# A change to a kernel

A Trainium2 kernel in Tile for eight cores. Each change is traced through the code before it is run; then its result is given, and at the end why.

## The inputs

From the reference program:

~~~python
kernel_name = 'mk_sandwich_d1_jaxref_r4_922294'
~~~

The reference program's inputs, by name, type and shape, before any split over the cores:

~~~text
L0_attn_x: bfloat16 [4, 2048, 256]
L0_attn_w_q: bfloat16 [256, 256]
L0_attn_w_k: bfloat16 [256, 256]
L0_attn_w_v: bfloat16 [256, 256]
L0_attn_w_o: bfloat16 [256, 256]
L0_attn_b_o: bfloat16 [256]
L0_ffn_gate_w: bfloat16 [8, 256]
L0_ffn_gate_b: bfloat16 [8]
L0_ffn_w1: bfloat16 [8, 512, 256]
L0_ffn_b1: bfloat16 [8, 512]
L0_ffn_w3: bfloat16 [8, 512, 256]
L0_ffn_b3: bfloat16 [8, 512]
L0_ffn_w2: bfloat16 [8, 256, 256]
L0_ffn_b2: bfloat16 [8, 256]
L0_ffn_sw1: bfloat16 [512, 256]
L0_ffn_sb1: bfloat16 [512]
L0_ffn_sw3: bfloat16 [512, 256]
L0_ffn_sb3: bfloat16 [512]
L0_ffn_sw2: bfloat16 [256, 256]
L0_ffn_sb2: bfloat16 [256]
~~~

## The kernel

This version passes the check below.

~~~python
from collections import deque
import numpy as np
import concourse.bass as bass
import concourse.tile as tile
from concourse import mybir
from concourse.kernels.custom_comms.mesh import tile_mesh_allgather_device
F32 = mybir.dt.float32
BF = mybir.dt.bfloat16
I32 = mybir.dt.int32
AF = mybir.ActivationFunctionType
OP = mybir.AluOpType
AX = mybir.AxisListType
D = 256
S = 2048
NQ = 1024
NE = 8
BIG = 3.0e38
ALL = [list(range(8))]
def input_shard_spec():
    e = ("core_a", "core_b", "hbm")
    return {
        "L0_attn_x": (("core_a", "core_b"), None, None),
        "L0_ffn_w1": (e, None, None),
        "L0_ffn_w3": (e, None, None),
        "L0_ffn_w2": (e, None, None),
        "L0_ffn_sw1": (e, None),
        "L0_ffn_sw3": (e, None),
        "L0_ffn_sw2": (e, None),
        "L0_ffn_b1": (e, None),
        "L0_ffn_b3": (e, None),
        "L0_ffn_sb1": (e,),
        "L0_ffn_sb3": (e,),
    }
def _key_tok(kt, c):
    p = np.arange(128)
    i = 64 * kt + (p % 64)
    return 2 * i + np.where(p < 64, c, 1 - c)
def _masks():
    m = np.zeros((2, 128, 192), np.float32)
    for c in range(2):
        k = _key_tok(2, c)[:, None]
        t = 2 * (128 + np.arange(64))[None, :] + c
        m[c, :, 0:64] = np.where(k <= t, BIG, 0.0)
        k = _key_tok(1, c)[:, None]
        t = 2 * np.arange(128)[None, :] + c
        m[c, :, 64:192] = np.where((k <= t) | ((k < 196) & (t < 196)), BIG, 0.0)
    return m
def _consts():
    c = np.zeros((128, 133), np.float32)
    c[:, 0:128] = np.eye(128)
    for j in range(4):
        c[32 * j + 16, 129 + j] = 1.0
        c[32 * j + 16, 128] = 1.0
    return c
def kernel(tc, ins, outs):
    nc = tc.nc
    nc_v, nc_s, nc_t, nc_g = nc.vector, nc.scalar, nc.tensor, nc.gpsimd
    x_in = ins["L0_attn_x"]
    out = outs[0]
    pid = nc.partition_id()
    par = pid % 2
    opar = 1 - par
    mask_d = nc.inline_tensor(_masks(), name="mask_c")
    const_d = nc.inline_tensor(_consts(), name="const_c")
    with tc.sbuf_pool(name="w", bufs=1) as wp, tc.sbuf_pool(name="mo", bufs=2) as mp, \
            tc.psum_pool(name="sc", bufs=2) as scp, tc.psum_pool(name="hp", bufs=2) as hp, \
            tc.psum_pool(name="yp", bufs=1) as yp, tc.psum_pool(name="vp", bufs=1) as vp:
        ppc = tc.sbuf_pool(name="pp", bufs=8)
        ppool = ppc.__enter__()
        tmpc = tc.sbuf_pool(name="tmp", bufs=1)
        tp = tmpc.__enter__()
        xv = x_in[0].rearrange("(k i two) d -> two i k d", i=64, two=2)
        def load_x(a):
            xk = mp.tile([128, 4, D], BF, name="xk")
            nc.sync.dma_start(xk[0:64], xv[bass.ds(par, 1), :, a:a + 4, :].rearrange("o i k d -> (o i) k d"))
            nc.sync.dma_start(xk[64:128], xv[bass.ds(opar, 1), :, a:a + 4, :].rearrange("o i k d -> (o i) k d"))
            return xk
        cst = wp.tile([128, 133], BF, name="cst")
        nc_g.dma_start(cst[:], const_d[:, :])
        xks = [load_x(0)]
        wn = tp.tile([128, 4, 2, D], BF, name="wn")
        for n, k in ((1, "w_k"), (0, "w_q"), (2, "w_v"), (3, "w_o")):
            nc.scalar.dma_start(wn[:, n], ins["L0_attn_" + k].rearrange("(a p) d -> p a d", p=128))
        en = tp.tile([128, 2, 4, D], BF, name="en")
        bcol = tp.tile([128, 2, 4, 1], BF, name="bcol")
        e2 = tp.tile([128, 2, D], BF, name="e2")
        sn = tp.tile([32, 2, 2, D], BF, name="sn")
        scol = tp.tile([32, 2, 2, 1], BF, name="scol")
        s2 = tp.tile([32, D], BF, name="s2")
        for n in range(2):
            k = ("1", "3")[n]
            ev_ = ins["L0_ffn_w" + k][0].rearrange("(a p two) d -> p two a d", p=128, two=2)
            nc.sync.dma_start(en[:, n].rearrange("p (q a) d -> p q a d", q=2), ev_)
        for n in range(2):
            k = ("1", "3")[n]
            bv_ = ins["L0_ffn_b" + k][0].rearrange("(a p two) -> p two a", p=128, two=2)
            nc.sync.dma_start(bcol[:, n].rearrange("p (q a) o -> p q a o", q=2), bv_[:, :, :, None])
            nc.sync.dma_start(sn[:, n], ins["L0_ffn_sw" + k].rearrange("(p two) d -> p two d", two=2))
            nc.sync.dma_start(scol[:, n], ins["L0_ffn_sb" + k].rearrange("(p two) -> p two", two=2)[:, :, None])
        nc.sync.dma_start(e2[:], ins["L0_ffn_w2"][0].rearrange("(a p) f -> p a f", p=128))
        nc.sync.dma_start(s2[:], ins["L0_ffn_sw2"][:, :])
        xks.append(load_x(4))
        xo = wp.tile([128, 8, D], BF, name="xo")
        xq = x_in[0].rearrange("(k i two) d -> two i k d", i=128, two=2)
        nc.sync.dma_start(xo[:], xq[bass.ds(par, 1)].rearrange("o i k d -> (o i) k d"))
        kone = wp.tile([128, 1], F32, name="kone")
        nc_v.tensor_copy(kone[:], cst[:, 128:129])
        msk = wp.tile([128, 192], BF, name="msk")
        nc_g.dma_start(msk[:], mask_d[bass.ds(par, 1), :, :].rearrange("o p f -> (o p) f"))
        ident = cst[:, 0:128]
        sel4 = cst[:, 129:133]
        gn = wp.tile([8, D], BF, name="gn")
        nc_g.dma_start(gn[:], ins["L0_ffn_gate_w"][:, :])
        gb = wp.tile([128, 8], F32, name="gb")
        nc_g.dma_start(gb[:], ins["L0_ffn_gate_b"][None, :].to_broadcast([128, 8]))
        b2n = wp.tile([9, D], BF, name="b2n")
        nc_g.dma_start(b2n[0:8], ins["L0_ffn_b2"][:, :])
        nc_g.dma_start(b2n[8:9], ins["L0_ffn_sb2"][None, :])
        def hb(shape, dt, name):
            return hp.tile(shape, dt, name=name, tag="h")
        def big(shape, dt, name):
            return scp.tile(shape, dt, name=name, tag="sc")
        ev = [0]
        def evac(o, i, bias=None):
            ev[0] += 1
            if ev[0] % 2 == 0:
                if bias is None:
                    nc_s.copy(o, i)
                else:
                    nc_s.activation(o, i, AF.Identity, bias=bias)
            else:
                if bias is None:
                    nc_v.tensor_copy(o, i)
                else:
                    nc_v.tensor_scalar(o, i, bias, None, OP.add)
        def rstd(v, n, tagp):
            y = mp.tile([128, n], F32, name=tagp + "y")
            ve = mp.tile([128, n], F32, name=tagp + "ve")
            t = mp.tile([128, n], F32, name=tagp + "t")
            nc_v.tensor_scalar(ve[:], v, 1e-5, None, OP.add)
            nc_v.tensor_scalar(y[:].bitcast(I32), ve[:].bitcast(I32), -0.5, 1597463007.0, OP.mult, OP.add)
            for _ in range(2):
                nc_v.scalar_tensor_tensor(t[:], y[:], -0.5, y[:], OP.mult, OP.mult)
                nc_v.tensor_tensor(t[:], t[:], ve[:], OP.mult)
                nc_v.scalar_tensor_tensor(y[:], t[:], 1.5, y[:], OP.add, OP.mult)
            return y
        def stats(srcs, tagp):
            n = len(srcs)
            bs = mp.tile([128, n, 6], F32, name=tagp + "bs")
            mv = mp.tile([128, n, 2], F32, name=tagp + "mv")
            for i, s_ in enumerate(srcs):
                nc_v.bn_stats(bs[:, i, :], s_)
                nc_v.bn_aggr(mv[:, i, :], bs[:, i, :])
            return mv, rstd(mv[:, :, 1], n, tagp)
        wqk = wp.tile([128, 2, 2, 512], BF, name="wqk")
        nc_g.memset(wqk[:], 0.0)
        wv = wp.tile([128, 2, D], BF, name="wv")
        wo = wp.tile([128, 4, D], BF, name="wo")
        won = tp.tile([128, 2, 16, 32], BF, name="won")
        nc_g.memset(won[:], 0.0)
        KT = wp.tile([128, 4, S], BF, name="KT")
        QT = wp.tile([128, 4, NQ], BF, name="QT")
        V = wp.tile([128, 16, 16, 32], BF, name="V")
        nc_g.memset(V[:, :, :, 16:32], 0.0)
        nc_g.memset(V[:, :, :, 16:17], 1.0)
        def prep_attn():
            for n in (1, 0, 2):
                ps = big([128, 2, 2, 128], BF, "wtp")
                for dk in range(2):
                    for a in range(2):
                        nc_t.transpose(ps[:, dk, a, :], wn[:, n, a, 128 * dk:128 * dk + 128], ident)
                if n < 2:
                    for dk in range(2):
                        evac(wqk[:, n, dk].rearrange("p (h m) -> p h m", m=32)[:, :, 0:16],
                             ps[:, dk].rearrange("p a (h m) -> p (a h) m", m=16))
                else:
                    evac(wv[:].rearrange("p a f -> p (a f)"), ps[:].rearrange("p k a f -> p (k a f)"))
        def prep_wo():
            nc_v.tensor_copy(won[:, :, :, 0:16], wn[:, 3].rearrange("p a (h m) -> p a h m", m=16))
            for b in range(2):
                ps = hb([128, 2, 2, 128], BF, "wtp2")
                for g in range(2):
                    for a in range(2):
                        nc_t.transpose(ps[:, g, a, :], won[:, a].rearrange("p h m -> p (h m)")[:, 128 * (2 * b + g):128 * (2 * b + g) + 128], ident)
                evac(wo[:, 2 * b:2 * b + 2].rearrange("p g o -> p (g o)"), ps[:].rearrange("p g a o -> p (g a o)"))
            nc.sync.dma_start(wo[16:17, 0, :], ins["L0_attn_b_o"][None, :])
        def stage(a):
            ps_ = big if a == 0 else hb
            if len(xks) <= a:
                xks.append(load_x(4 * a))
            xk = xks[a]
            mv, rs = stats([xk[:, i, :] for i in range(4)], "l1")
            yield
            xl = mp.tile([128, 4, D], BF, name="xl")
            for i in range(4):
                eng = nc_v if a == 0 or i % 2 else nc_g
                eng.tensor_scalar(xl[:, i], xk[:, i], mv[:, i, 0:1], rs[:, i:i + 1], OP.subtract, OP.mult)
            yield
            xT = mp.tile([128, 2, 512], BF, name="xT")
            ps = ps_([128, 2, 4, 128], BF, "xtp")
            for i in range(4):
                for dk in range(2):
                    nc_t.transpose(ps[:, dk, i, :], xl[:, i, 128 * dk:128 * dk + 128], ident)
            for dk in range(2):
                evac(xT[:, dk], ps[:, dk].rearrange("p u f -> p (u f)"))
            yield
            c0 = 512 * a
            xq_ = [xT[:, dk].rearrange("p (k f) -> p k f", f=128)[:, :, 0:64] for dk in range(2)]
            for g in range(4):
                ps = ps_([128, 512], F32, "kps")
                for dk in range(2):
                    nc_t.matmul(ps[:], wqk[:, 1, dk, 128 * g:128 * g + 128], xT[:, dk], start=dk == 0, stop=dk == 1)
                evac(KT[:, g, c0:c0 + 512], ps[:], kone[:, 0:1])
                if g % 2:
                    yield
            for g in range(0, 4, 2):
                ps = ps_([128, 2, 256], F32, "qps")
                for w in range(2):
                    for dk in range(2):
                        nc_t.matmul(ps[:, w], wqk[:, 0, dk, 128 * (g + w):128 * (g + w) + 128], xq_[dk], start=dk == 0, stop=dk == 1)
                evac(QT[:, g:g + 2, 256 * a:256 * a + 256], ps[:])
            yield
            for u in range(0, 4, 2):
                ps = ps_([128, 2, D], F32, "vps")
                for w in range(2):
                    for dk in range(2):
                        nc_t.matmul(ps[:, w], xT[:, dk, 128 * (u + w):128 * (u + w) + 128], wv[:, dk], start=dk == 0, stop=dk == 1)
                evac(V[:, 4 * a + u:4 * a + u + 2, :, 0:16], ps[:].rearrange("p w (h m) -> p w h m", m=16))
            yield
        WC = 2880
        mine = tp.tile([128, WC], BF, name="mine")
        wall = wp.tile([128, 8, WC], BF, name="wall")
        wsh = wp.tile([128, 2, 2, 2, 256], BF, name="wsh")
        gT = wp.tile([128, 2, 8], BF, name="gT")
        def prep_experts():
            ec0 = tp.tile([128, 2, 4], F32, name="ec0")
            nc_v.tensor_copy(ec0[:], en[:, :, :, 0])
            for n in range(2):
                for t in range(4):
                    nc_v.tensor_scalar(en[:, n, t], en[:, n, t], ec0[:, n, t:t + 1], None, OP.subtract)
            nc_v.tensor_copy(en[:, :, :, 0:1], bcol[:])
            sc0 = tp.tile([32, 2, 2], F32, name="sc0")
            nc_v.tensor_copy(sc0[:], sn[:, :, :, 0])
            for n in range(2):
                for q in range(2):
                    nc_v.tensor_scalar(sn[:, n, q], sn[:, n, q], sc0[:, n, q:q + 1], None, OP.subtract)
            nc_v.tensor_copy(sn[:, :, :, 0:1], scol[:])
            yield
            for n in range(2):
                for dk in range(2):
                    ps = hb([128, 4, 128], BF, "etp")
                    for t in range(4):
                        nc_t.transpose(ps[:, t], en[:, n, t, 128 * dk:128 * dk + 128], ident)
                    evac(mine[:, 1024 * n + 512 * dk:1024 * n + 512 * dk + 512], ps[:].rearrange("p t f -> p (t f)"))
            ps = hb([128, 2, 2, 128], BF, "etp2")
            for fk in range(2):
                for a in range(2):
                    nc_t.transpose(ps[:, fk, a], e2[:, a, 128 * fk:128 * fk + 128], ident)
            evac(mine[:, 2048:2560], ps[:].rearrange("p k a f -> p (k a f)"))
            ps = hb([128, 320], BF, "etp3")
            for n in range(2):
                for dk in range(2):
                    for q in range(2):
                        o_ = 128 * n + 64 * dk + 32 * q
                        nc_t.transpose(ps[:, o_:o_ + 32], sn[:, n, q, 128 * dk:128 * dk + 128], ident[0:32, 0:32])
            for fk in range(2):
                nc_t.transpose(ps[:, 256 + 32 * fk:256 + 32 * fk + 32], s2[:, 128 * fk:128 * fk + 128], ident[0:32, 0:32])
            evac(mine[:, 2560:2880], ps[:])
            yield
            tile_mesh_allgather_device(tc, wall[:], mine[:], "R p f -> S p R f", replica_groups=ALL)
        def prep_rest():
            ps = hb([128, 2, 8], BF, "gtp")
            for dk in range(2):
                nc_t.transpose(ps[:, dk], gn[:, 128 * dk:128 * dk + 128], ident[0:8, 0:8])
            nc_v.tensor_copy(gT[:], ps[:])
            for n in range(2):
                for dk in range(2):
                    for q in range(2):
                        o_ = 2560 + 128 * n + 64 * dk + 32 * q
                        nc_g.tensor_copy(wsh[:, n, dk, q].rearrange("p (r f) -> p r f", f=32), wall[:, :, o_:o_ + 32])
        def w13(e, n, dk, par_, half):
            if e < 8:
                o_ = 1024 * n + 512 * dk + 256 * par_ + 128 * half
                return wall[:, e, o_:o_ + 128]
            return wsh[:, n, dk, par_, 128 * half:128 * half + 128]
        def w2(e, fk):
            if e < 8:
                return wall[:, e, 2048 + 256 * fk:2048 + 256 * fk + 256]
            return wall[:, :, 2816 + 32 * fk:2816 + 32 * fk + 32]
        cw_d = nc.dram_tensor("cw_d", [4, 8, 256], BF)
        def post(c, ctx):
            q0, nq, T = 256 * c, 256, 2
            tail = c == 3
            at = hb([128, T, D], F32, "at")
            for t in range(T):
                for hg in range(4):
                    nc_t.matmul(at[:, t], ctx[hg][:, 128 * t:128 * t + 128], wo[:, hg], start=hg == 0, stop=hg == 3)
            mv, rs = stats([at[:, t] for t in range(T)], "l2")
            x1 = mp.tile([128, T, D], F32, name="x1")
            for t in range(T):
                nc_v.tensor_scalar(x1[:, t], at[:, t], mv[:, t, 0:1], rs[:, t:t + 1], OP.subtract, OP.mult)
            yield
            nc_v.tensor_tensor(x1[:], x1[:], xo[:, q0 // 128:q0 // 128 + T], OP.add)
            yield
            mv, rs = stats([x1[:, t] for t in range(T)], "l3")
            xt = mp.tile([128, T, D], BF, name="xt")
            for t in range(T):
                nc_v.tensor_scalar(xt[:, t], x1[:, t], mv[:, t, 0:1], rs[:, t:t + 1], OP.subtract, OP.mult)
            yield
            xtT = mp.tile([128, 2, nq], BF, name="xtT")
            ps = hb([128, 2, T, 128], BF, "xtps")
            for t in range(T):
                for dk in range(2):
                    nc_t.transpose(ps[:, dk, t], xt[:, t, 128 * dk:128 * dk + 128], ident)
            nc_v.tensor_copy(xtT[:].rearrange("p k f -> p (k f)"), ps[:].rearrange("p k t f -> p (k t f)"))
            yield
            lg = hb([128, T, 8], F32, "lg")
            for t in range(T):
                for dk in range(2):
                    nc_t.matmul(lg[:, t], xtT[:, dk, 128 * t:128 * t + 128], gT[:, dk], start=dk == 0, stop=dk == 1)
            nc_g.memset(xtT[0:1, 0, :], 1.0)
            mx = mp.tile([128, T, 1], F32, name="mx")
            pr = mp.tile([128, T, 8], F32, name="pr")
            bi = mp.tile([128, T, 8], F32, name="bi")
            m8 = mp.tile([128, T, 8], F32, name="m8")
            su = mp.tile([128, T, 1], F32, name="su")
            cwb = mp.tile([128, T, 9], BF, name="cwb")
            nc_g.memset(cwb[:, :, 8:9], 1.0)
            nc_v.tensor_reduce(out=mx[:, :, 0], in_=lg[:], axis=AX.X, op=OP.max)
            nc_v.tensor_tensor(pr[:], lg[:], mx[:].to_broadcast([128, T, 8]), OP.subtract)
            nc_s.activation(pr[:], pr[:], AF.Exp)
            nc_v.tensor_reduce(out=su[:, :, 0], in_=pr[:], axis=AX.X, op=OP.add)
            nc_v.reciprocal(su[:], su[:])
            nc_v.tensor_tensor(pr[:], pr[:], su[:].to_broadcast([128, T, 8]), OP.mult)
            nc_v.tensor_tensor(bi[:], pr[:], gb[:, None, :].to_broadcast([128, T, 8]), OP.add)
            for t in range(T):
                nc_v.max(m8[:, t], bi[:, t])
            nc_v.tensor_tensor(bi[:], bi[:], m8[:, :, 1:2].to_broadcast([128, T, 8]), OP.is_ge)
            nc_v.tensor_tensor(cwb[:, :, 0:8], bi[:], pr[:], OP.mult)
            yield
            cwT = mp.tile([9, nq], BF, name="cwT")
            ps = hb([9, T, 128], BF, "cwt")
            for t in range(T):
                nc_t.transpose(ps[:, t], cwb[:, t], ident)
            nc_v.tensor_copy(cwT[:], ps[:].rearrange("p t f -> p (t f)"))
            cwB = mp.tile([128, 8, nq], BF, name="cwB")
            cwH = mp.tile([8, nq], BF, name="cwH")
            nc_v.tensor_scalar(cwH[:], cwT[0:8, :], 0.5, None, OP.mult)
            nc.sync.dma_start(cw_d[c], cwH[:])
            nc.sync.dma_start(cwB[:], cw_d[c:c + 1].to_broadcast([128, 8, nq]))
            yield
            moeq.append(moe(c, x1, xtT, cwT, cwB))
        def moe(c, x1, xtT, cwT, cwB):
            q0, nq, T = 256 * c, 256, 2
            tail = c == 3
            y = yp.tile([128, T, D], F32, name="y", tag="y")
            for t in range(T):
                nc_t.matmul(y[:, t], cwT[:, 128 * t:128 * t + 128], b2n[:], start=t == 0, stop=False)
            def down(e, a_, last):
                for t in range(T):
                    for fk in range(2):
                        nc_t.matmul(y[:, t], a_[:, fk, 128 * t:128 * t + 128], w2(e, fk), start=False, stop=last and fk == 1 and t == 1)
            P_ = {}
            def front(n, e, half):
                if half == 0:
                    P_[e] = mp.tile([128, 2, 2, nq], BF, name="pe", bufs=3)
                if tail and n % 3:
                    hh = big([128, 2, 2, nq], F32, "hh")
                    h3, h1 = hh[:, 0], hh[:, 1]
                else:
                    h3, h1 = hb([128, 2, nq], F32, "h3")[:], hb([128, 2, nq], F32, "h1")[:]
                for q in range(2):
                    for dk in range(2):
                        nc_t.matmul(h3[:, q], w13(e, 1, dk, q, half), xtT[:, dk], start=dk == 0, stop=dk == 1)
                for q in range(2):
                    for dk in range(2):
                        nc_t.matmul(h1[:, q], w13(e, 0, dk, q, half), xtT[:, dk], start=dk == 0, stop=dk == 1)
                hs = mp.tile([128, 2, nq], BF, name="hs", bufs=3)
                nc_s.copy(hs[:], h3)
                nc_v.tensor_tensor(P_[e][:, :, half], h1, hs[:], OP.mult)
            def mid(e):
                pe = P_[e]
                nc_v.tensor_scalar(pe[:], pe[:], 7.0, None, OP.min)
                nc_v.tensor_scalar(pe[:, 1], pe[:, 1], -7.0, 1.0, OP.max, OP.add)
                nc_g.tensor_tensor(pe[:, 1], pe[:, 0], pe[:, 1], OP.mult)
            def gate(e):
                th = mp.tile([128, 2, nq], BF, name="th", bufs=3)
                nc_s.activation(th[:], P_[e][:, 0], AF.Tanh, scale=0.851)
                if e < 8 and tail:
                    nc_v.scalar_tensor_tensor(th[:], th[:], 1.0, cwB[:, e:e + 1, :].to_broadcast([128, 2, nq]), OP.add, OP.mult)
                else:
                    nc_v.tensor_scalar(th[:], th[:], 1.0, 0.5 if e == 8 else None, OP.add, OP.mult if e == 8 else OP.bypass)
                    if e < 8:
                        nc_g.tensor_tensor(th[:], th[:], cwB[:, e:e + 1, :].to_broadcast([128, 2, nq]), OP.mult)
                return th
            def act(e, th):
                aa = mp.tile([128, 2, nq], BF, name="aa", bufs=3)
                nc_v.tensor_tensor(aa[:], th[:], P_[e][:, 1], OP.mult)
                return aa
            order = (8, 0, 1, 2, 3, 4, 5, 6, 7)
            th = None
            dq = []
            for n, e in enumerate(order):
                p = order[n - 1] if n else None
                front(2 * n, e, 0)
                if n:
                    th = gate(p)
                if dq:
                    down(*dq.pop(0), False)
                yield
                if n:
                    dq.append((p, act(p, th)))
                front(2 * n + 1, e, 1)
                mid(e)
                yield
            th = gate(7)
            down(*dq.pop(0), False)
            if not tail:
                yield
            aa = act(7, th)
            if not tail:
                yield
            down(7, aa, True)
            mv, rs = stats([y[:, t] for t in range(T)], "l4")
            ln = mp.tile([128, T, D], F32, name="ln")
            for t in range(T):
                nc_v.tensor_scalar(ln[:, t], y[:, t], mv[:, t, 0:1], rs[:, t:t + 1], OP.subtract, OP.mult)
            ot = mp.tile([128, T, D], BF, name="ot")
            (nc_v if tail else nc_g).tensor_tensor(ot[:], ln[:], x1[:], OP.add)
            rx = rxp.tile([128, 8, T, D], BF, name="rx")
            tile_mesh_allgather_device(tc, rx[:], ot[:], "R p t f -> S p R t f", replica_groups=ALL)
            for b in range(4):
                for z in range(2):
                    ov = out[b].rearrange("(k p two) d -> two p k d", p=128, two=2)[z]
                    nc.sync.dma_start(ov[:, T * c:T * c + T], rx[:, 2 * b + z])
            yield
        slots = []
        for c in range(4):
            c0 = len(slots)
            if c == 0:
                slots.append((c, None, [(hg, 2, 128, 128, 128 * hg) for hg in range(4)]))
                slots.append((c, None, [(hg, 3, 192, 64, 64 * hg) for hg in range(4)]))
            for hg in range(4):
                for k in range(2 * c):
                    slots.append((c, hg, [(hg, 2 * k, 0, 256, 0), (hg, 2 * k + 1, 0, 256, 256)]))
                if c == 0:
                    slots.append((c, hg, [(hg, 0, 0, 256, 0), (hg, 1, 0, 256, 256)]))
                else:
                    slots.append((c, hg, [(hg, 4 * c, 0, 256, 256), (hg, 4 * c + 3, 192, 64, 0), (hg, 4 * c + 1, 64, 192, 64)]))
            if c > 0:
                slots.insert(c0 + 2, (c, None, [(hg, 4 * c + 2, 128, 128, 128 * hg) for hg in range(4)]))
        def mtt(ap, m):
            nc_v.tensor_tensor(ap, ap, m, OP.min)
        def mask(P, c, hg, blocks):
            if hg is None:
                w_ = blocks[0][3]
                for b in range(2):
                    v = P[:, b, 0:4 * w_].rearrange("p (g f) -> p g f", f=w_)[:, :, 0:64]
                    mtt(v, msk[:, None, 0:64].to_broadcast([128, 4, 64]))
            elif c == 0:
                mtt(P[:, :, 256:384], msk[:, None, 64:192].to_broadcast([128, 2, 128]))
            elif blocks[0][1] == 4 * c:
                mtt(P[:, :, 256:320], msk[:, None, 0:64].to_broadcast([128, 2, 64]))
                mtt(P[:, 0, 0:128].rearrange("p (g f) -> p g f", f=64), msk[:, None, 0:64].to_broadcast([128, 2, 64]))
                mtt(P[:, 1, 0:128].rearrange("p (g f) -> p g f", f=64), msk[:, None, 0:64].to_broadcast([128, 2, 64]))
        pvt = [None]
        ctxs = {}
        edge = {}
        def pv(c, hg, blocks, Ps):
            todo = [(b_, Ps) for b_ in blocks]
            first = blocks[0][1] == 0
            last = c == 0 or blocks[0][1] == 4 * c
            if first:
                pvt[0] = vp.tile([128, 256], F32, name="pv", tag="pv")
            if last:
                todo += [(b_, P_) for b_, P_ in edge[c] if b_[0] == hg]
            t = pvt[0]
            for n, ((_, kt, lo, w_, off), P_) in enumerate(todo):
                for j in range(4):
                    nc_t.matmul(t[32 * j:32 * j + 32, lo:256], V[:, kt, 4 * hg + j, :], P_[j // 2][:, j % 2, off:off + w_],
                                start=kt == 0, stop=last and n == len(todo) - 1)
            if last:
                cs = mp.tile([128, 256], BF, name="cs", bufs=3)
                nc_v.tensor_copy(cs[:], t[:])
                late.append((c, hg, cs))
        late, late2 = [], []
        def norm():
            while late2:
                c, hg, cs, rx_ = late2.pop(0)
                sb = hb([128, 256], F32, "sb")
                for t in range(2):
                    nc_t.matmul(sb[:, 128 * t:128 * t + 128], rx_[:, t], ident, start=True, stop=True)
                cn = mp.tile([128, 256], BF, name=f"cn{hg}")
                nc_v.tensor_tensor(cn[:], cs[:], sb[:], OP.mult)
                ctxs.setdefault(c, []).append(cn)
                if hg == 3:
                    postq.append(post(c, ctxs[c]))
            while late:
                c, hg, cs = late.pop(0)
                st_ = hb([128, 2, 4], F32, "st")
                for t in range(2):
                    nc_t.matmul(st_[:, t], cs[:, 128 * t:128 * t + 128], sel4, start=True, stop=True)
                rt = mp.tile([128, 2, 4, 1], F32, name="rt")
                nc_v.reciprocal(rt[:, :, :, 0], st_[:])
                rx_ = mp.tile([128, 2, 128], BF, name="rx_")
                nc_g.tensor_copy(rx_[:].rearrange("p t (j m) -> p t j m", m=32), rt[:].to_broadcast([128, 2, 4, 32]))
                late2.append((c, hg, cs, rx_))
        postq, moeq, stq = deque(), deque(), deque()
        def step(q, n=1):
            while n > 0 and q:
                if next(q[0], StopIteration) is StopIteration:
                    q.popleft()
                else:
                    n -= 1
            return n
        prep_attn()
        for _ in stage(0):
            pass
        for _ in prep_experts():
            pass
        prep_wo()
        tmpc.__exit__(None, None, None)
        rxc = tc.sbuf_pool(name="rx", bufs=2, reuse_waits="tile")
        rxp = rxc.__enter__()
        man = tc.manual_schedule(engines={mybir.EngineType.PE, mybir.EngineType.DVE, mybir.EngineType.Activation})
        man.__enter__()
        pend = []
        cur = -1
        stages = [stage(1), stage(2), stage(3)]
        stq.extend(stages)
        for i, (c, hg, blocks) in enumerate(slots):
            if c != cur:
                cur = c
                if c > 0:
                    while stq and stages[c - 1] in stq:
                        step(stq)
                if c == 1:
                    prep_rest()
            Ps = []
            wid = sum(b_[3] for b_ in blocks)
            for h2 in range(2):
                sc = big([128, 2, 512], F32, "sc")
                P = ppool.tile([128, 2, 512], BF, name="P" if hg is not None else "PL", bufs=8 if hg is not None else 4)
                Ps.append(P)
                for g, kt, lo, w_, off in blocks:
                    for b in range(2):
                        j = 2 * h2 + b
                        nc_t.matmul(sc[:, b, off:off + w_], KT[32 * j:32 * j + 32, g, 128 * kt:128 * kt + 128],
                                    QT[32 * j:32 * j + 32, g, 256 * c + lo:256 * c + 256], start=True, stop=True)
                nc_s.activation(P[:, :, 0:wid], sc[:, :, 0:wid], AF.Exp, scale=0.25)
            norm()
            if len(pend) >= 2:
                pv(*pend.pop(0))
            for P in Ps:
                mask(P, c, hg, blocks)
            if hg is None:
                edge.setdefault(c, []).extend((b_, Ps) for b_ in blocks)
            else:
                pend.append((c, hg, blocks, Ps))
            if moeq:
                step(moeq, 1 + (c == 1 or i % 3 == 0))
                if i % 3 == 0:
                    step(stq)
            else:
                step(stq, 2 if i % 2 == 0 or c == 0 else 1)
            if i % 2 == 0:
                step(postq)
        for p_ in pend:
            norm()
            pv(*p_)
        norm()
        norm()
        step(moeq, 1000)
        step(postq, 1000)
        step(moeq, 1000)
        man.__exit__(None, None, None)
        rxc.__exit__(None, None, None)
        ppc.__exit__(None, None, None)
~~~

## The check

Each version is built for the chip and then run in the instruction-level simulator with its race detector on. The run must end, and the outputs must be finite and agree with the reference within bounds. A version can fail by a data race, a semaphore race, a deadlock, NaN or inf, wrong values, a read of memory that it has not written, or a refusal by the build. The simulator fills memory that was never written with NaN and refuses most reads of bytes that still belong to an earlier tile. Tile gives a tile its slot at its first write; tiles of one tag take their slots in the order in which the code first writes them, while other ready work may be reordered; a deadlock over slots is found when the kernel is built. The race detector takes semaphore waits and drains, with what follows from them, as order. Queue order serves between TensorE's matmuls and transposes, except in the row-tile case below; on another engine it does not order a compute instruction's write after an earlier compute instruction's read, whatever the distance. It also counts as data races, when nothing orders them, two engines on one PSUM bank and 32-partition quadrant, reads included; two matmuls from different row tiles of one tiling mode into one bank and quadrant; and two Pool instructions in which different Q7 cores both read or both write the same 16 partitions, the cores being counted from each operand's start partition. A wait on an engine's compute instruction covers its earlier compute instructions. Most reads of SBUF or PSUM bytes last written under another tensor's name are refused, padding included.

## Change 1, to the kernel above

~~~diff
--- before.py
+++ after.py
@@ -190,7 +190,6 @@
                 xks.append(load_x(4 * a))
             xk = xks[a]
             mv, rs = stats([xk[:, i, :] for i in range(4)], "l1")
-            yield
             xl = mp.tile([128, 4, D], BF, name="xl")
             for i in range(4):
                 eng = nc_v if a == 0 or i % 2 else nc_g
@@ -237,13 +236,13 @@
             nc_v.tensor_copy(ec0[:], en[:, :, :, 0])
             for n in range(2):
                 for t in range(4):
-                    nc_v.tensor_scalar(en[:, n, t], en[:, n, t], ec0[:, n, t:t + 1], None, OP.subtract)
+                    nc_g.tensor_scalar(en[:, n, t], en[:, n, t], ec0[:, n, t:t + 1], None, OP.subtract)
             nc_v.tensor_copy(en[:, :, :, 0:1], bcol[:])
             sc0 = tp.tile([32, 2, 2], F32, name="sc0")
             nc_v.tensor_copy(sc0[:], sn[:, :, :, 0])
             for n in range(2):
                 for q in range(2):
-                    nc_v.tensor_scalar(sn[:, n, q], sn[:, n, q], sc0[:, n, q:q + 1], None, OP.subtract)
+                    nc_g.tensor_scalar(sn[:, n, q], sn[:, n, q], sc0[:, n, q:q + 1], None, OP.subtract)
             nc_v.tensor_copy(sn[:, :, :, 0:1], scol[:])
             yield
             for n in range(2):
@@ -376,7 +375,10 @@
                     for dk in range(2):
                         nc_t.matmul(h1[:, q], w13(e, 0, dk, q, half), xtT[:, dk], start=dk == 0, stop=dk == 1)
                 hs = mp.tile([128, 2, nq], BF, name="hs", bufs=3)
-                nc_s.copy(hs[:], h3)
+                if inloop[0]:
+                    nc_v.tensor_copy(hs[:], h3)
+                else:
+                    nc_s.copy(hs[:], h3)
                 nc_v.tensor_tensor(P_[e][:, :, half], h1, hs[:], OP.mult)
             def mid(e):
                 pe = P_[e]
@@ -422,10 +424,10 @@
                 yield
             down(7, aa, True)
             mv, rs = stats([y[:, t] for t in range(T)], "l4")
-            ln = mp.tile([128, T, D], F32, name="ln")
+            ln = mp.tile([128, T, D], F32, name="ln", bufs=1)
             for t in range(T):
                 nc_v.tensor_scalar(ln[:, t], y[:, t], mv[:, t, 0:1], rs[:, t:t + 1], OP.subtract, OP.mult)
-            ot = mp.tile([128, T, D], BF, name="ot")
+            ot = mp.tile([128, T, D], BF, name="ot", bufs=1)
             (nc_v if tail else nc_g).tensor_tensor(ot[:], ln[:], x1[:], OP.add)
             rx = rxp.tile([128, 8, T, D], BF, name="rx")
             tile_mesh_allgather_device(tc, rx[:], ot[:], "R p t f -> S p R t f", replica_groups=ALL)
@@ -480,31 +482,41 @@
                     nc_t.matmul(t[32 * j:32 * j + 32, lo:256], V[:, kt, 4 * hg + j, :], P_[j // 2][:, j % 2, off:off + w_],
                                 start=kt == 0, stop=last and n == len(todo) - 1)
             if last:
-                cs = mp.tile([128, 256], BF, name="cs", bufs=3)
+                cs = mp.tile([128, 256], BF, name="cs", bufs=6)
                 nc_v.tensor_copy(cs[:], t[:])
-                late.append((c, hg, cs))
-        late, late2 = [], []
-        def norm():
-            while late2:
-                c, hg, cs, rx_ = late2.pop(0)
-                sb = hb([128, 256], F32, "sb")
+                late.setdefault(c, []).append(cs)
+                if hg == 3:
+                    postq.append(after(c, late[c] if c < 3 else late[c][3:]))
+                elif c == 3 and hg == 2:
+                    postq.append(norm(c, late[c][0:3], 2))
+        def norm(c, css, pairs):
+            n = len(css)
+            st_ = hb([128, 4, 2, 4], F32, "st")
+            for k, cs in enumerate(css):
                 for t in range(2):
-                    nc_t.matmul(sb[:, 128 * t:128 * t + 128], rx_[:, t], ident, start=True, stop=True)
-                cn = mp.tile([128, 256], BF, name=f"cn{hg}")
-                nc_v.tensor_tensor(cn[:], cs[:], sb[:], OP.mult)
-                ctxs.setdefault(c, []).append(cn)
-                if hg == 3:
-                    postq.append(post(c, ctxs[c]))
-            while late:
-                c, hg, cs = late.pop(0)
-                st_ = hb([128, 2, 4], F32, "st")
-                for t in range(2):
-                    nc_t.matmul(st_[:, t], cs[:, 128 * t:128 * t + 128], sel4, start=True, stop=True)
-                rt = mp.tile([128, 2, 4, 1], F32, name="rt")
-                nc_v.reciprocal(rt[:, :, :, 0], st_[:])
-                rx_ = mp.tile([128, 2, 128], BF, name="rx_")
-                nc_g.tensor_copy(rx_[:].rearrange("p t (j m) -> p t j m", m=32), rt[:].to_broadcast([128, 2, 4, 32]))
-                late2.append((c, hg, cs, rx_))
+                    nc_t.matmul(st_[:, k, t], cs[:, 128 * t:128 * t + 128], sel4, start=True, stop=True)
+            rt = mp.tile([128, 4, 2, 4, 1], F32, name="rt")
+            nc_v.reciprocal(rt[:, 0:n, :, :, 0], st_[:, 0:n])
+            rx_ = mp.tile([128, 4, 2, 128], BF, name="rx_", bufs=1)
+            (nc_g if n > 1 else nc_v).tensor_copy(rx_[:, 0:n].rearrange("p k t (j m) -> p (k t j) m", m=32),
+                                                  rt[:, 0:n].rearrange("p k t j o -> p (k t j) o").to_broadcast([128, 8 * n, 32]))
+            yield
+            for k0 in range(0, n, 2):
+                m = min(2, n - k0)
+                sb = hb([128, 2, 256], F32, "sb")
+                for k in range(m):
+                    for t in range(2):
+                        nc_t.matmul(sb[:, k, 128 * t:128 * t + 128], rx_[:, k0 + k, t], ident, start=True, stop=True)
+                for k in range(m):
+                    cn = mp.tile([128, 256], BF, name=f"cn{len(ctxs.setdefault(c, []))}")
+                    nc_v.tensor_tensor(cn[:], css[k0 + k][:], sb[:, k], OP.mult)
+                    ctxs[c].append(cn)
+                yield
+        def after(c, css):
+            yield from norm(c, css, 2)
+            yield from post(c, ctxs[c])
+        late = {}
+        inloop = [True]
         postq, moeq, stq = deque(), deque(), deque()
         def step(q, n=1):
             while n > 0 and q:
@@ -516,6 +528,9 @@
         prep_attn()
         for _ in stage(0):
             pass
+        stages = [stage(1), stage(2), stage(3)]
+        stq.extend(stages)
+        step(stq)
         for _ in prep_experts():
             pass
         prep_wo()
@@ -526,8 +541,6 @@
         man.__enter__()
         pend = []
         cur = -1
-        stages = [stage(1), stage(2), stage(3)]
-        stq.extend(stages)
         for i, (c, hg, blocks) in enumerate(slots):
             if c != cur:
                 cur = c
@@ -548,7 +561,6 @@
                         nc_t.matmul(sc[:, b, off:off + w_], KT[32 * j:32 * j + 32, g, 128 * kt:128 * kt + 128],
                                     QT[32 * j:32 * j + 32, g, 256 * c + lo:256 * c + 256], start=True, stop=True)
                 nc_s.activation(P[:, :, 0:wid], sc[:, :, 0:wid], AF.Exp, scale=0.25)
-            norm()
             if len(pend) >= 2:
                 pv(*pend.pop(0))
             for P in Ps:
@@ -557,21 +569,22 @@
                 edge.setdefault(c, []).extend((b_, Ps) for b_ in blocks)
             else:
                 pend.append((c, hg, blocks, Ps))
+            busy = bool(moeq)
+            step(moeq)
+            if postq and (i % 2 or not busy):
+                step(postq)
+            if stq and (not busy or i % 3 == 0):
+                step(stq, 2 if c == 0 else 1)
+        inloop[0] = False
+        for p_ in pend:
+            pv(*p_)
+            step(postq)
+            step(moeq)
+        while postq:
+            step(moeq)
+            step(postq)
             if moeq:
-                step(moeq, 1 + (c == 1 or i % 3 == 0))
-                if i % 3 == 0:
-                    step(stq)
-            else:
-                step(stq, 2 if i % 2 == 0 or c == 0 else 1)
-            if i % 2 == 0:
-                step(postq)
-        for p_ in pend:
-            norm()
-            pv(*p_)
-        norm()
-        norm()
-        step(moeq, 1000)
-        step(postq, 1000)
+                step(moeq)
         step(moeq, 1000)
         man.__exit__(None, None, None)
         rxc.__exit__(None, None, None)
~~~

### Trace

1. Hunks in order.
 - `stage`: one `yield` dropped, so a stage has six yields.
 - `prep_experts`: ten `tensor_scalar` calls move from `nc_v` to `nc_g`, on `en` and `sn`.
 - `front`: while `inloop[0]` holds, the `h3` copy goes to VectorE.
 - `moe`: `ln` and `ot` get `bufs=1`.
 - `pv`/`norm`: `cs` gets six slots; `norm` becomes a generator over several heads, with `st_`, `rt`, `rx_` (one slot), `sb` enlarged; `after` chains `norm` and `post`.
 - Stage 1's first step moves ahead of `prep_experts`.
 - The main loop and tail are stepped differently; all `norm()` calls go.

2. Names. `inloop`, `late` and `stages` are closure names read only when generators run, and all three are assigned before the slot loop. `post(c, ctxs[c])` is evaluated after `yield from norm(...)`, by which time `ctxs[c]` exists. `pairs` is unused. For c = 3, `late[c][0:3]` and `late[c][3:]` give heads 0–2 and 3, and `cn{len(...)}` yields cn0..cn3 in head order. `wo[:, hg]` therefore meets the right `ctx[hg]`.

3. Space in `mp`, per partition. `cs`: 3 more × 512 = +1536. `rx_`: 2 × 512 = 1024 becomes 1 × 2048, +1024. `rt`: 2 × 32 becomes 2 × 128, +192. `ln`: −2048. `ot`: −1024. Net −320 bytes, so the kernel does not grow there. PSUM: `sb` is [128, 2, 256] F32, 2048 bytes, one bank; `st_` is 128 bytes. The eight banks (4 + 2 + 1 + 1) stand as before.

4. GpSimd subtracts. `nc_g.tensor_scalar(en[:, n, t], ..., ec0[:, n, t:t + 1], ...)` works in SBUF with an fp32 scalar column, in place at identical addresses. Could it race with `nc_v.tensor_copy(en[:, :, :, 0:1], bcol[:])`? Tile tracks the overlap across engines and adds the semaphore. All operands start at partition 0, so each Q7 core handles its own partitions in every such instruction, `sn` with 32 partitions included. Column 0 is overwritten only after the subtract, as the values need.

5. Early stage 1. `step(stq)` runs stage 1 through `xl`. `len(xks)` is 2, so no load is added; `xks[1]` comes from `load_x(4)`. Its tiles lie in `mp`, not in `tmp`, so the later `tmpc.__exit__` touches none. `xl` and `xk` have two slots; `load_x(8)` takes the slot of `xks[0]`, whose readers all precede. No `evac` moves, so nothing else shifts.

6. Does attention still see K, Q and V? Before c's first slot, `while stq and stages[c - 1] in stq: step(stq)` finishes stage c, which writes KT, QT and V for that range. An exhausted stage is popped and the next gets one step; that is harmless.

7. Slot deadlock is the serious question, as PE, DVE and Activation follow code order. Slots: c = 0 is i = 0–5, c = 1 is 6–18, c = 2 is 19–39, c = 3 is 40–68. For c = 0, `pv` closes heads 0–3 at i = 4, 5, 6, 7. `after(0)` enters at 7 and steps there, not busy: norm yields at 7, 8, 9, post yields at 10–15, `moeq.append` at 16. Four `cs` are live; c = 1 head 0 has slots 6, 7, 9 and closes at 11, after the readers at 8 and 9. Six slots suffice.

8. Middle trip. moe(0) has 18 + 2 + 1 = 21 yields, i = 17–37, popped at 38. `after(1)` enters at 20 with busy true, so it steps at odd i: norm 21, 23, 25; post 27–37; append at 39. Head 0 of c = 2 has slots 19, 20, 22, 23, 24 and closes at 26, past the norm. x1(1), xtT(1), cwB(1) sit beside those of c = 0, two slots each. moe(1) runs 40–60. `after(2)` enters at 41, norm 41, 43, 45, post 47–57, append 59. x1(2) is first written at 47; x1(0)'s last reader, the `ot` add, was emitted at 37. No later reader holds the slot.

9. Last trip. At 61 the exhausted moe(1) is popped and moe(2) takes its first step; `y` (one slot) was read by moe(1) at 60. Head 2 of c = 3 ends at 61 and closes at 63: `norm(3, ...)` yields at 63, 65, 67. After the loop, `pv` of slot 67 and a postq step retire it. `pv` of 68 appends `after(3, ...)`: two norm yields, six post yields, then the append. x1(3) takes x1(1)'s slot, free since 60. moe(2) has taken eight loop steps and two tail steps; the eleven left fit into the `while postq` iterations with two moe steps each. moe(3) follows, and `step(moeq, 1000)` drains it. `rx_` with one slot: the first norm of c = 3 has emitted its `sb` matmuls before the second writes `rx_`. No cycle appears.

10. `hp` holds two tiles. Each `st_`, `sb`, `at`, `lg` is read before its generator yields, and `front` consumes both h3 and h1 within the call. Nothing spans a yield, so interleaving cannot pin a bank.

11. Operands of `norm`. `st_[:, k, t]` gets single start/stop matmuls; with n = 3 or 1 only `0:n` is read, so the unwritten rest stays untouched. The Trainium skill's PSUM page says `first_mm` clears bits over the bank, not data, so neighbouring finished groups survive. `rx_`'s (k t j) merge has strides 256, 128, 32, which fold. GpSimd reads `rt` in SBUF, not PSUM. The `sb` multiply has one PSUM input; m = 1 reads only `sb[:, 0]`.

12. `nc_v.tensor_copy(hs[:], h3)` reads PSUM into SBUF, and the following `tensor_tensor` reads `h1` plus SBUF `hs`: one PSUM input, the limit that page sets for VectorE. The same-engine read of `hs` is a tracked dependency. `inloop[0]` is false for moe(3).

13. `ot` with one slot: the next `ot` must wait for the allgather to read the former. The collective's body is not printed; Tile records `ot[:]` as its operand, and with two slots ot(2) already reused ot(0)'s bytes. `ln` is read by the `ot` add alone. These waits only delay.

14. Weighing. No certain fault was met: values keep their formulas, space falls, and emission order satisfies every slot. The riskiest new access is the sixth-slot `cs` reuse beside deferred `norm`, closed by `if postq and (i % 2 or not busy)`, which runs the norm's readers before the next heads close. What doubt remains lies in the unseen collective and the single `ot` slot. A pass is forecast.

Verdict before the run: it passes the check (chance of passing: 86 in 100).

### Result

The version passed the check.

## Why change 1 passed

A near version deadlocked:

~~~text
concourse.bass_interp.DeadlockException: Deadlock detected!
Tile x1_2541 (needed by I-2542, InstTensorScalarPtr from kernel.py::300) is waiting for a slot of tag 'x1' (without tag= or offset=, a tile's tag is its name) of pool 'mo' (bufs=2); all of that tag's slots are held by x1_1702, x1_965.
Tile pv_2631 (needed by I-2632, InstMatmult from kernel.py::479) is waiting for a slot of tag 'pv' (without tag= or offset=, a tile's tag is its name) of pool 'vp' (bufs=1); all of that tag's slots are held by pv_2310.
If the tiles on a line above must be live at the same time, raise bufs= for their tag or give some of them another tag.
[cut]
~~~

From that version to this one:

~~~diff
--- before.py
+++ after.py
@@ -376,5 +376,8 @@
                         nc_t.matmul(h1[:, q], w13(e, 0, dk, q, half), xtT[:, dk], start=dk == 0, stop=dk == 1)
                 hs = mp.tile([128, 2, nq], BF, name="hs", bufs=3)
-                nc_s.copy(hs[:], h3)
+                if inloop[0]:
+                    nc_v.tensor_copy(hs[:], h3)
+                else:
+                    nc_s.copy(hs[:], h3)
                 nc_v.tensor_tensor(P_[e][:, :, half], h1, hs[:], OP.mult)
             def mid(e):
@@ -514,4 +517,5 @@
             yield from post(c, ctxs[c])
         late = {}
+        inloop = [True]
         postq, moeq, stq = deque(), deque(), deque()
         def step(q, n=1):
@@ -566,12 +570,11 @@
             else:
                 pend.append((c, hg, blocks, Ps))
-            if postq and (i % 2 or not moeq or c == 1):
+            busy = bool(moeq)
+            step(moeq)
+            if postq and (i % 2 or not busy):
                 step(postq)
-                if c < 2:
-                    step(stq)
-            elif moeq and not (c == 2 and stq and i % 3 == 0):
-                step(moeq)
-            else:
+            if stq and (not busy or i % 3 == 0):
                 step(stq, 2 if c == 0 else 1)
+        inloop[0] = False
         for p_ in pend:
             pv(*p_)
~~~

Most at risk was the two-slot tag `x1`. The manual schedule keeps VectorE in code order, so the write of post(2)'s `x1` must be emitted after the `ot` add of moe(0), the last reader of post(0)'s `x1`. Otherwise VectorE waits for that add, which runs on GpSimd and reads `ln`, and the writes of `ln` stand behind the waiting write on VectorE.

This version steps moe on every trip with the unconditional `step(moeq)`. moe(0) needs 21 steps, i = 17–37; post(2) first writes `x1` at i = 47.

In the slot loop the near version stepped moe only in `elif moeq and not (c == 2 and stq and i % 3 == 0)`, so every postq step took moe's turn. By hand, moe(0) gets i = 17–20 and then at most the 13 even trips 22–46: at most 17 of 21 steps when `x1` is due. The message fits: `x1_2541` waits with both slots held by `x1_1702` and `x1_965`, by order likely post(1)'s and post(0)'s. The `pv` line is likely a follow-on, since the `cs` copy that frees `pv_2310` sits on the blocked VectorE.

The deciding rule is slot reuse under code order, from the code and the message. Nothing of the near version reaches a chip.

The trace in hindsight. Step 8 decided it: "x1(2) is first written at 47; x1(0)'s last reader, the `ot` add, was emitted at 37" recounts correctly, as do the 21 moe steps, the six-slot `cs` times and the 11 moe(2) steps left for the tail. Step 1 is false in "ten `tensor_scalar` calls": 8 on `en` plus 4 on `sn` make twelve. Step 2 is false in "read only when generators run": the plain function `pv` reads `late`, and the slot loop itself reads `stages`; that all three are assigned before the loop is true and is what matters. Step 14 ranks `cs` reuse as riskiest and credits the postq line; the near version broke on `x1`, kept right by `step(moeq)`. Step 13 rests on the unprinted collective body; the pass settles its single-slot `ot` in the simulator only.

To carry over. When a change reorders how interleaved generators are stepped under a manual schedule, count for each small-slot tag the trip of the last reader of the old tile and the trip of the first write that needs its slot.
